# Compressed interaction network over gathered embeddings with a top MLP

A Trainium2 kernel in raw Bass, and a series of changes to it. Each change is traced through the code, then its result is given.

The kernel works through eight batch tiles of 128 rows: GPSIMD gathers 24 embeddings per row, and the vector engine splits them into three bf16 parts that the tensor engine transposes and the scalar engine copies into x0parts. For each work item a field chunk is spread over up to 128 rows, either by selector matmuls into one of two PSUM buffers or by broadcast DMA into one of three spread_in buffers; the vector engine multiplies it by x1 or common, and the tensor engine contracts the product three steps later (two in the prologue) into acc2 or acc1. Side rounds listed in SIDE pass through the single PSUM bank misc: the transposes of parts and x2, the x0t extraction, and the gram matmuls, each copied out by the scalar engine. Counting semaphores such as pairs_done, main_done, spread_ready, common_done, misc_ready and misc_free order the engines. After the last tile, gram is folded with w2 and a three-layer MLP writes y.

## The inputs

The reference program's inputs, by name, type and shape:

~~~text
dense_ctx: float32 [1024, 16]
ids: int32 [1024, 24]
tbl_0: float32 [1000, 16]
tbl_1: float32 [125000, 16]
tbl_2: float32 [125000, 16]
tbl_3: float32 [1250, 16]
tbl_4: float32 [1000, 16]
tbl_5: float32 [12500, 16]
tbl_6: float32 [1250, 16]
tbl_7: float32 [12500, 16]
tbl_8: float32 [1000, 16]
tbl_9: float32 [1250, 16]
tbl_10: float32 [1000, 16]
tbl_11: float32 [1250, 16]
tbl_12: float32 [12500, 16]
tbl_13: float32 [1250, 16]
tbl_14: float32 [1000, 16]
tbl_15: float32 [1250, 16]
tbl_16: float32 [1250, 16]
tbl_17: float32 [12500, 16]
tbl_18: float32 [1000, 16]
tbl_19: float32 [125000, 16]
tbl_20: float32 [125000, 16]
tbl_21: float32 [125000, 16]
tbl_22: float32 [1250, 16]
tbl_23: float32 [125000, 16]
W_top1: float32 [208, 512]
b_top1: float32 [512]
W_top2: float32 [512, 256]
b_top2: float32 [256]
W_top3: float32 [256, 1]
L0_rec_W0: float32 [576, 64]
L0_rec_W1: float32 [1536, 64]
L0_rec_W2: float32 [1536, 64]
~~~

## The kernel

This version passes the check below.

~~~python
from contextlib import ExitStack
import numpy as np
import concourse.bass as bass
from concourse import mybir
F32 = mybir.dt.float32
BF16 = mybir.dt.bfloat16
I32 = mybir.dt.int32
ALU = mybir.AluOpType
ACT = mybir.ActivationFunctionType
AX_X = mybir.AxisListType.X
P = 128
B, F, D = 1024, 24, 16
H = 64
TILES = B // P
COLS = D * P
BLK = 512
HALF = 2 * BLK
PARTS = 3
FP = PARTS * F
N1 = 512
N2 = 256
JS = F // 2 + 1
J_CHUNK = P // F
L1_CHUNKS = -(-JS // J_CHUNK)
L1_ROWS = [F * min(J_CHUNK, JS - J_CHUNK * c) for c in range(L1_CHUNKS)]
COMMON_ROWS = J_CHUNK * F
L2_CHUNKS = F // 2
SEL_L2 = 0
SEL_L1 = SEL_L2 + L2_CHUNKS * P
SEL_COMMON = SEL_L1 + L1_CHUNKS * COMMON_ROWS
SEL_FIELDS = SEL_COMMON + COMMON_ROWS
SEL_COLS = SEL_FIELDS + F
L2_ITEMS = [("L2", c, h) for c in range(L2_CHUNKS) for h in range(2)]
L1_ITEMS = [[("L1", c, h) for c in range(L1_CHUNKS)] for h in range(2)]
L2_BEFORE, L2_BETWEEN = 14, 4
FULL = (L2_ITEMS[:L2_BEFORE] + L1_ITEMS[0] + L2_ITEMS[L2_BEFORE:L2_BEFORE + L2_BETWEEN] + L1_ITEMS[1]
        + L2_ITEMS[L2_BEFORE + L2_BETWEEN:])
PER_STEP = len(FULL)
FIRST_ITEMS = L1_ITEMS[0] + L1_ITEMS[1]
PRO = len(FIRST_ITEMS)
LAG = 3
PAIR_BUFS = 6
COMMON_AT = (11, 12)
DMA_CHUNKS = [c for c in range(L2_CHUNKS) if c % 4]
DMA_BUFS = 3
def by_dma(what):
    return what[0] == "L2" and what[1] in DMA_CHUNKS
def spread_list(items, commons):
    uses = []
    for n, what in enumerate(items):
        uses += [("common", h) for h in range(2) if commons and n == COMMON_AT[h]]
        if not by_dma(what):
            uses.append(("item", n))
    return uses
SPREADS = spread_list(FULL, True)
SPREADS_LAST = spread_list(L2_ITEMS, False)
SPLIT_AT = 5
SIDE = {4: ("x2t", 0), 5: ("x2t", 1), 7: ("xt", 0), 9: ("xt", 1), 10: ("gram", 0), 13: ("gram", 1),
        15: ("gram", 2), 16: ("gram", 3), 18: ("x0t", 0)}
SIDE_FIRST = {n: s for n, s in SIDE.items() if s[0] in ("xt", "x0t")}
SIDE_LAST = {n: s for n, s in SIDE.items() if s[0] != "xt"}
GK = 4
GROUPS = P // 8
NC = L2_CHUNKS + 1
def build_tower(nc, ids, tables, w0a, w0b, w1, w2, wt1a, wt1b, bt1, wt2, bt2, wt3, dense_t, sel_in,
                mask_in, ident_in, out):
    with ExitStack() as ctx:
        def sb(name, shape, dt=F32):
            return ctx.enter_context(nc.sbuf_tensor(name, shape, dt))
        def sem(name):
            return ctx.enter_context(nc.semaphore(name))
        sel = sb("sel", [FP, SEL_COLS], BF16)
        mask = sb("mask", [P, 8])
        ident = sb("ident", [P, P])
        ident_b = sb("ident_b", [P, P], BF16)
        w0_a = sb("w0_a", [COMMON_ROWS, L1_CHUNKS, H])
        w0_b = sb("w0_b", [COMMON_ROWS, L1_CHUNKS, H])
        w0 = sb("w0", [COMMON_ROWS, L1_CHUNKS, H])
        w1_sb = sb("w1_sb", [P, L2_CHUNKS, H])
        w2_sb = sb("w2_sb", [P, L2_CHUNKS, H])
        wt1a_sb = sb("wt1a_sb", [P, N1])
        wt1b_sb = sb("wt1b_sb", [H + D, N1])
        wt2_sb = sb("wt2_sb", [P, N1 // P, N2])
        wt3_sb = sb("wt3_sb", [P, N2 // P])
        bt1_sb = sb("bt1_sb", [P, N1 // P])
        bt2_sb = sb("bt2_sb", [P, N2 // P])
        ids_sb = sb("ids_sb", [P, TILES, F], I32)
        emb = [sb(f"emb{s}", [P, F * D]) for s in range(2)]
        rest = sb("rest", [P, F * D])
        parts = sb("parts", [P, D, FP], BF16)
        x0parts = [sb(f"x0parts{s}", [FP, COLS], BF16) for s in range(2)]
        common = sb("common", [COMMON_ROWS, COLS])
        x1 = [sb(f"x1_{s}", [P, COLS]) for s in range(2)]
        spread_in = [sb(f"spread_in{s}", [P, COLS]) for s in range(DMA_BUFS)]
        pairs = [sb(f"pairs{s}", [P, HALF]) for s in range(PAIR_BUFS)]
        x2 = sb("x2", [P, 2, BLK])
        x2t = sb("x2t", [P, GROUPS, H])
        x0diag = sb("x0diag", [P, GROUPS, 2, 8, NC])
        gram = sb("gram", [P, NC, B])
        z1 = sb("z1", [P, 2 * TILES, BLK // D])
        zin_b = sb("zin_b", [H + D, B])
        h2 = sb("h2", [P, N2 // P, B])
        y = sb("y", [1, B])
        def h1(m):
            return x1[m // 2][:, (m % 2) * B:(m % 2 + 1) * B]
        x0_dram = [nc.dram_tensor(f"x0_dram{s}", (F, COLS), F32).ap() for s in range(2)]
        spread = [ctx.enter_context(nc.psum_tensor(f"spread{s}", [P, HALF], F32)) for s in range(2)]
        acc2 = ctx.enter_context(nc.psum_tensor("acc2", [P, 2, BLK], F32))
        acc1 = ctx.enter_context(nc.psum_tensor("acc1", [P, BLK], F32))
        misc = ctx.enter_context(nc.psum_tensor("misc", [P, BLK], F32))
        misc_b = misc[0:FP, :].bitcast(BF16)
        const_in = sem("const_in")
        mlp_in = sem("mlp_in")
        ids_in = sem("ids_in")
        const_done = sem("const_done")
        gathered = [sem(f"gathered{s}") for s in range(2)]
        split_step = sem("split_step")
        misc_ready = sem("misc_ready")
        misc_free = sem("misc_free")
        spread_ready = sem("spread_ready")
        common_done = sem("common_done")
        x0_stored = [sem(f"x0_stored{s}") for s in range(2)]
        spread_landed = [sem(f"spread_landed{s}") for s in range(DMA_BUFS)]
        pairs_done = sem("pairs_done")
        main_done = sem("main_done")
        x1_done = sem("x1_done")
        z1_done = sem("z1_done")
        x2_done = sem("x2_done")
        z_ready = sem("z_ready")
        z_fold = sem("z_fold")
        z_copied = sem("z_copied")
        mlp_ready = sem("mlp_ready")
        mlp_done = sem("mlp_done")
        stored = sem("stored")
        def item(i, n):
            return PRO + PER_STEP * i + n
        def uses_of(i):
            return SPREADS if has_next(i) else SPREADS_LAST
        def spread_number(i, use):
            return (2 + PRO) + len(SPREADS) * i + uses_of(i).index(use)
        def spread_slot(i, use):
            return uses_of(i).index(use) % 2
        def rounds(i):
            return 2 if isinstance(i, int) and i == 0 else 2 + len(SIDE_FIRST) + len(SIDE) * (i - 1)
        def side_of(i):
            if isinstance(i, int) and i == 0:
                return SIDE_FIRST
            if isinstance(i, int) and i == TILES - 1:
                return SIDE_LAST
            return SIDE
        def items_of(i):
            return L2_ITEMS if isinstance(i, int) and i == TILES - 1 else FULL
        def has_next(i):
            return not (isinstance(i, int) and i == TILES - 1)
        def has_last(i):
            return not (isinstance(i, int) and i == 0)
        def after(eng, s, value):
            if not (isinstance(value, int) and value <= 0):
                eng.wait_ge(s, value)
        def cols(h, half):
            return slice((2 * h + half) * BLK, (2 * h + half + 1) * BLK)
        def group_cols(t, k):
            return t[:, k * P:(k + 1) * P]
        def steps(eng, body):
            body(0, 0)
            with eng.Fori(0, (TILES - 2) // 2) as turn:
                body(turn * 2 + 1, 1)
                body(turn * 2 + 2, 0)
            body(TILES - 1, 1)
        block = ctx.enter_context(nc.Block())
        @block.sync
        def _(sp):
            sp.dma_start(ids_sb[:, :, :], ids.rearrange("(t p) f -> p t f", p=P)).then_inc(ids_in, 16)
            for dst, src in ((sel, sel_in), (ident, ident_in), (mask, mask_in), (w0_a, w0a), (w0_b, w0b),
                             (w1_sb, w1), (w2_sb, w2)):
                sp.dma_start(dst[:], src).then_inc(const_in, 16)
            for dst, src in ((wt1a_sb[:, :], wt1a), (wt1b_sb[:, :], wt1b), (wt2_sb[:, :, :], wt2), (wt3_sb[:, :], wt3),
                             (bt1_sb[:, :], bt1), (bt2_sb[:, :], bt2), (zin_b[H:H + D, :], dense_t)):
                sp.dma_start(dst, src).then_inc(mlp_in, 16)
            def load_spread(j, i, slot):
                c, buf = DMA_CHUNKS[j], j % DMA_BUFS
                items = items_of(i)
                if j >= DMA_BUFS:
                    sp.wait_ge(pairs_done, item(i, items.index(("L2", DMA_CHUNKS[j - DMA_BUFS], 1))) + 1)
                elif has_last(i):
                    sp.wait_ge(pairs_done, item(i, FULL.index(("L2", DMA_CHUNKS[j - DMA_BUFS], 1)) - PER_STEP) + 1)
                if j == 0:
                    sp.wait_ge(x0_stored[slot], (i - slot) * 8 + 16)
                for e in range(2):
                    sp.dma_start(spread_in[buf][e * H:(e + 1) * H, :],
                                 x0_dram[slot][2 * c + e:2 * c + e + 1, :].to_broadcast([H, COLS]))\
                        .then_inc(spread_landed[buf], 16)
            def body(i, slot):
                for j in range(len(DMA_CHUNKS)):
                    load_spread(j, i, slot)
            steps(sp, body)
            sp.wait_ge(mlp_done, 8 + 4 + 2)
            sp.dma_start(out.rearrange("b o -> o b"), y[:, :]).then_inc(stored, 16)
            sp.wait_ge(stored, 16)
        @block.gpsimd
        def _(pool):
            pool.wait_ge(ids_in, 16)
            for t in range(TILES):
                if t >= 2:
                    pool.wait_ge(split_step, 4 * (t - 1))
                e3 = emb[t % 2][:, :].rearrange("p (f d) -> p f d", f=F)
                for f in range(F):
                    pool.indirect_dma_start(
                        out=e3[:, f, :], out_offset=None, in_=tables[f],
                        in_offset=bass.IndirectOffsetOnAxis(ap=ids_sb[:, t, f:f + 1], axis=0),
                    ).then_inc(gathered[t % 2], 16)
        @block.vector
        def _(dve):
            dve.wait_ge(const_in, 16 * 7)
            dve.tensor_copy(ident_b[:, :], ident[:, :]).then_inc(const_done, 1)
            dve.tensor_tensor(w0[:, :, :], w0_a[:, :, :], w0_b[:, :, :], ALU.add).then_inc(const_done, 1)
            for k in range(GROUPS):
                last = dve.tensor_copy(x0diag[:, k, :, :, L2_CHUNKS],
                                       mask[:, :].rearrange("p (a b) -> p a b", a=1).to_broadcast([P, 2, 8]))
            last.then_inc(const_done, 1)
            def split(t, slot, before):
                src = emb[slot][:, :].rearrange("p (f d) -> p d f", f=F)
                r = rest[:, :].rearrange("p (d f) -> p d f", f=F)
                dve.wait_ge(gathered[slot], (t - slot) * (8 * F) + 16 * F)
                after(dve, misc_ready, before)
                dve.tensor_copy(parts[:, :, 0:F], src).then_inc(split_step, 1)
                dve.wait_ge(split_step, 4 * t + 1)
                dve.tensor_tensor(r, src, parts[:, :, 0:F], ALU.subtract).then_inc(split_step, 1)
                dve.wait_ge(split_step, 4 * t + 2)
                dve.tensor_copy(parts[:, :, F:2 * F], r).then_inc(split_step, 1)
                dve.wait_ge(split_step, 4 * t + 3)
                dve.tensor_tensor(parts[:, :, 2 * F:3 * F], r, parts[:, :, F:2 * F], ALU.subtract)\
                    .then_inc(split_step, 1)
            def product(number, what, source, slot, buf):
                layer, c, h = what
                rows = P if layer == "L2" else L1_ROWS[c]
                other = x1[slot] if layer == "L2" else common
                after(dve, main_done, number - PAIR_BUFS + 1)
                dve.tensor_tensor(pairs[buf][0:rows, :], source[0:rows, :],
                                  other[0:rows, h * HALF:(h + 1) * HALF], ALU.mult).then_inc(pairs_done, 1)
            def sum_x1(tile, h):
                dve.tensor_reduce(z1[:, bass.ds(tile * 2 + h, 1), :].rearrange("p a (k r) -> p (a k) r", r=8),
                                  acc1[:, :].rearrange("p (k d r) -> p k r d", d=D, r=8),
                                  AX_X, ALU.add).then_inc(z1_done, 1)
            split(0, 0, 0)
            for n, what in enumerate(FIRST_ITEMS):
                dve.wait_ge(common_done, what[2] + 1)
                if n == 5:
                    dve.wait_ge(x1_done, 1)
                dve.wait_ge(spread_ready, 2 + n + 1)
                product(n, what, spread[n % 2], 0, n % PAIR_BUFS)
                if n == 5:
                    sum_x1(0, 0)
            z_at0 = [n for n, w in enumerate(FULL) if w[0] == "L1" and w[2] == 0][-1] + LAG + 3
            def body(i, slot):
                for n, what in enumerate(items_of(i)):
                    layer, c, h = what
                    if n == SPLIT_AT and has_next(i):
                        split(i + 1, 1 - slot, last_transposes(i))
                    if c == 0 and layer == "L2":
                        dve.wait_ge(x1_done, 2 * i + h + 1)
                    if c == 0 and layer == "L1":
                        dve.wait_ge(common_done, 2 * (i + 1) + h + 1)
                    if n == z_at0 and has_next(i):
                        dve.wait_ge(x1_done, 2 * (i + 1) + 1)
                    if by_dma(what):
                        j = DMA_CHUNKS.index(c)
                        source = spread_in[j % DMA_BUFS][:, h * HALF:(h + 1) * HALF]
                        landed = len(DMA_CHUNKS) // DMA_BUFS * i + j // DMA_BUFS + 1
                        dve.wait_ge(spread_landed[j % DMA_BUFS], 32 * landed)
                    else:
                        source = spread[spread_slot(i, ("item", n))]
                        dve.wait_ge(spread_ready, spread_number(i, ("item", n)) + 1)
                    product(item(i, n), what, source, slot, n % PAIR_BUFS)
                    if n == 1:
                        sum_x1(i, 1)
                    if n == z_at0 and has_next(i):
                        sum_x1(i + 1, 0)
            def last_transposes(i):
                if isinstance(i, int) and i == 0:
                    return 2
                order = [s for _, s in sorted(SIDE.items())]
                done = order.index(("xt", 1)) + 1
                if isinstance(i, int) and i == 1:
                    return 2 + 2
                return rounds(i) - len(SIDE) + done
            steps(dve, body)
        @block.scalar
        def _(act):
            def copy(dst, src):
                return act.activation(dst, src, ACT.Copy)
            def take(number, what, slot, i):
                kind, r = what
                act.wait_ge(misc_ready, number + 1)
                if kind == "xt":
                    copy(x0parts[1 - slot][:, :].rearrange("p (k d r) -> p d k r", d=D, r=8)[:, r * 8:(r + 1) * 8],
                         misc_b.rearrange("p (d k r) -> p d k r", d=8, r=8)).then_inc(misc_free, 1)
                elif kind == "x0t":
                    x0 = misc[:, 0:GROUPS * F].rearrange("p (k e c) -> p k e c", k=GROUPS, e=2)
                    for b in range(8):
                        last = act.activation(x0diag[:, :, :, b, 0:L2_CHUNKS], x0, ACT.Copy, scale=mask[:, b:b + 1])
                    last.then_inc(misc_free, 1)
                elif kind == "x2t":
                    copy(x2t[:, r * 8:(r + 1) * 8, :].rearrange("p (e k) h -> p k e h", e=2),
                         misc[:, :].rearrange("p (k e h) -> p k e h", k=4, e=2)).then_inc(misc_free, 1)
                else:
                    at = (i - 1) * P + r * GK * 8
                    copy(gram[:, :, bass.ds(at, GK * 8)],
                         misc[:, 0:GK * 8 * NC].rearrange("p (b c) -> p c b", c=NC)).then_inc(misc_free, 1)
            def take_common(number, buf, h, tile, slot):
                if h == 0:
                    after(act, x0_stored[1 - slot], (tile - 1 + slot) * 8)
                act.wait_ge(spread_ready, number + 1)
                copy(common[:, h * HALF:(h + 1) * HALF], spread[buf][0:COMMON_ROWS, :]).then_inc(common_done, 1)
                if h == 1:
                    act.wait_ge(common_done, 2 * tile + 2)
                    act.dma_start(x0_dram[slot], common[0:F, :]).then_inc(x0_stored[slot], 16)
            def take_x1(last_item, h, slot):
                act.wait_ge(main_done, last_item + 1)
                for half in range(2):
                    for dup in range(2):
                        last = copy(x1[slot][dup * H:(dup + 1) * H, cols(h, half)], acc1[half * H:(half + 1) * H, :])
                last.then_inc(x1_done, 1)
            def take_x2(last_item, h):
                act.wait_ge(main_done, last_item + 1)
                copy(x2[:, h, :], acc2[:, h, :]).then_inc(x2_done, 1)
            act.wait_ge(const_in, 16 * 7)
            take(0, ("xt", 0), 1, 0)
            take(1, ("xt", 1), 1, 0)
            for h in range(2):
                take_common(h, h, h, 0, 0)
            for h in range(2):
                take_x1(3 * h + 2, h, 0)
            def last_l1(h):
                return [n for n, w in enumerate(FULL) if w[0] == "L1" and w[2] == h][-1]
            def body(i, slot):
                side = side_of(i)
                if has_last(i):
                    take_x2(item(i, -2), 0)
                    take_x2(item(i, -1), 1)
                at = {}
                rnd = 0
                for n in range(len(items_of(i)) + LAG):
                    if n in side:
                        take(rounds(i) + rnd, side[n], slot, i)
                        rnd += 1
                    if has_next(i):
                        for h in range(2):
                            if n == COMMON_AT[h]:
                                use = ("common", h)
                                take_common(spread_number(i, use), spread_slot(i, use), h, i + 1, 1 - slot)
                        for h in range(2):
                            if n == last_l1(h) + LAG:
                                take_x1(item(i, last_l1(h)), h, 1 - slot)
            steps(act, body)
            act.wait_ge(main_done, item(TILES - 1, len(L2_ITEMS)))
            for h in range(2):
                copy(x2[:, h, :], acc2[:, h, :]).then_inc(x2_done, 1)
            base = rounds(TILES - 1) + len(SIDE_LAST)
            for r, what in enumerate([("x2t", 0), ("x2t", 1)] + [("gram", r) for r in range(4)]):
                take(base + r, what, 0, TILES)
            act.wait_ge(z1_done, 2 * TILES)
            for half in range(2):
                copy(zin_b[0:H, :].rearrange("p (t e b) -> p e t b", e=2, b=BLK // D)[:, half],
                     z1[half * H:(half + 1) * H, :, :]).then_inc(z_copied, 1)
            act.wait_ge(z_fold, 1)
            for b in range(2):
                copy(gram[H:P, L2_CHUNKS, b * BLK:(b + 1) * BLK], acc1[b * H:(b + 1) * H, :]).then_inc(z_copied, 1)
            for n in range(8):
                m, b = n // 2, n % 2
                act.wait_ge(mlp_ready, n + 1)
                if n == 0:
                    act.wait_ge(mlp_in, 16 * 7)
                act.activation(h1(m)[:, b * BLK:(b + 1) * BLK], spread[n % 2][:, 0:BLK], ACT.Relu,
                               bias=bt1_sb[:, m:m + 1]).then_inc(mlp_done, 1)
            for n in range(4):
                m, b = n // 2, n % 2
                act.wait_ge(mlp_ready, 8 + n + 1)
                act.activation(h2[:, m, b * BLK:(b + 1) * BLK], spread[n % 2][:, 0:BLK], ACT.Relu,
                               bias=bt2_sb[:, m:m + 1]).then_inc(mlp_done, 1)
            for b in range(2):
                act.wait_ge(mlp_ready, 12 + b + 1)
                copy(y[:, b * BLK:(b + 1) * BLK], spread[b][0:1, 0:BLK]).then_inc(mlp_done, 1)
        @block.tensor
        def _(pe):
            def spread_x0(first, rows, src, h, ring):
                for half in range(2):
                    last = pe.matmul(spread[ring][0:rows, half * BLK:(half + 1) * BLK], sel[:, first:first + rows],
                                     src[:, cols(h, half)], start=True, stop=True)
                last.then_inc(spread_ready, 1)
            def spread_item(what, x0, x0_next, ring):
                layer, c, h = what
                if layer == "L2":
                    spread_x0(SEL_L2 + c * P, P, x0, h, ring)
                else:
                    spread_x0(SEL_L1 + c * COMMON_ROWS, L1_ROWS[c], x0_next, h, ring)
            def contract(number, what, tile, buf):
                layer, c, h = what
                if c == 0 and layer == "L2":
                    after(pe, x2_done, 2 * (tile - 1) + h + 1)
                if c == 0 and layer == "L1":
                    after(pe, z1_done, 2 * tile + h)
                pe.wait_ge(pairs_done, number + 1)
                chunks = L2_CHUNKS if layer == "L2" else L1_CHUNKS
                for half in range(2):
                    rows = P if layer == "L2" else L1_ROWS[c]
                    w = w1_sb[:, c, :] if layer == "L2" else w0[0:rows, c, :]
                    acc = acc2[half * H:(half + 1) * H, h, :] if layer == "L2" else acc1[half * H:(half + 1) * H, :]
                    last = pe.matmul(acc, w, pairs[buf][0:rows, half * BLK:(half + 1) * BLK],
                                     start=(c == 0), stop=(c == chunks - 1))
                last.then_inc(main_done, 1)
            def side_waits(number, what, i):
                after(pe, misc_free, number)
                if what[0] == "x2t":
                    pe.wait_ge(x2_done, 2 * i)
            def side_round(number, what, slot, i):
                kind, r = what
                if kind == "xt":
                    pe.wait_ge(split_step, 4 * (i + 1) + 4)
                    for d in range(8):
                        last = pe.transpose(misc_b[:, d * P:(d + 1) * P], parts[:, r * 8 + d, :], ident_b[:, :])
                elif kind == "x0t":
                    for k in range(GROUPS):
                        last = pe.matmul(misc[:, k * F:(k + 1) * F], group_cols(x0parts[slot][:, :], k),
                                         sel[:, SEL_FIELDS:SEL_FIELDS + F], start=True, stop=True)
                elif kind == "x2t":
                    for k in range(4):
                        last = pe.transpose(misc[:, k * P:(k + 1) * P], group_cols(x2[:, r, :], k), ident[:, :])
                else:
                    for k in range(GK):
                        for e in range(2):
                            last = pe.matmul(misc[e * H:(e + 1) * H, k * 8 * NC:(k + 1) * 8 * NC],
                                             x2t[:, r * GK + k, :], x0diag[:, r * GK + k, e, :, :],
                                             start=True, stop=True)
                last.then_inc(misc_ready, 1)
            pe.wait_ge(const_done, 3)
            side_round(0, ("xt", 0), 1, -1)
            side_waits(1, ("xt", 1), -1)
            side_round(1, ("xt", 1), 1, -1)
            pe.wait_ge(misc_free, 2)
            for h in range(2):
                spread_x0(SEL_COMMON, COMMON_ROWS, x0parts[0], h, h)
            for n, what in enumerate(FIRST_ITEMS):
                if n < 2:
                    pe.wait_ge(common_done, n + 1)
                else:
                    pe.wait_ge(pairs_done, n - 1)
                spread_item(what, None, x0parts[0], n % 2)
                if n >= 2:
                    contract(n - 2, FIRST_ITEMS[n - 2], 0, (n - 2) % PAIR_BUFS)
            for n in range(PRO - 2, PRO):
                contract(n, FIRST_ITEMS[n], 0, n % PAIR_BUFS)
            def body(i, slot):
                side = side_of(i)
                items = items_of(i)
                rnd = 0
                uses = uses_of(i)
                for n, what in enumerate(items):
                    late = n in side and side[n][0] == "x2t"
                    if n in side:
                        side_waits(rounds(i) + rnd, side[n], i)
                        if not late:
                            side_round(rounds(i) + rnd, side[n], slot, i)
                    todo = [("common", h) for h in range(2) if has_next(i) and n == COMMON_AT[h]]
                    todo += [] if by_dma(what) else [("item", n)]
                    for use in todo:
                        q = uses.index(use)
                        if q < 2 and not has_last(i):
                            pe.wait_ge(pairs_done, item(i, q - 2) + 1)
                        elif q < 2:
                            pe.wait_ge(pairs_done, item(i, SPREADS[q - 2][1] - PER_STEP) + 1)
                        elif uses[q - 2][0] == "item":
                            pe.wait_ge(pairs_done, item(i, uses[q - 2][1]) + 1)
                        else:
                            pe.wait_ge(common_done, 2 + 2 * i + uses[q - 2][1] + 1)
                        buf = spread_slot(i, use)
                        if use[0] == "common":
                            if use[1] == 0:
                                order = [s for _, s in sorted(side.items())]
                                pe.wait_ge(misc_free, rounds(i) + order.index(("xt", 1)) + 1)
                            spread_x0(SEL_COMMON, COMMON_ROWS, x0parts[1 - slot], use[1], buf)
                        else:
                            spread_item(what, x0parts[slot], x0parts[1 - slot], buf)
                    if n >= LAG:
                        old = items[n - LAG]
                        contract(item(i, n - LAG), old, i if old[0] == "L2" else i + 1, (n - LAG) % PAIR_BUFS)
                    elif has_last(i):
                        contract(item(i, n - LAG), FULL[n - LAG], i - 1, (n - LAG) % PAIR_BUFS)
                    if late:
                        side_round(rounds(i) + rnd, side[n], slot, i)
                    rnd += n in side
            steps(pe, body)
            count = len(L2_ITEMS)
            for n in range(count - LAG, count):
                contract(item(TILES - 1, n), L2_ITEMS[n], TILES - 1, n % PAIR_BUFS)
            pe.wait_ge(x2_done, 2 * TILES)
            base = rounds(TILES - 1) + len(SIDE_LAST)
            side_waits(base, ("x2t", 0), TILES)
            side_round(base, ("x2t", 0), 0, TILES)
            side_waits(base + 1, ("x2t", 1), TILES)
            side_round(base + 1, ("x2t", 1), 0, TILES)
            pe.wait_ge(misc_free, base + 2)
            for r in range(4):
                side_waits(base + 2 + r, ("gram", r), TILES)
                side_round(base + 2 + r, ("gram", r), 0, TILES)
            pe.wait_ge(misc_free, base + 6)
            for c in range(L2_CHUNKS):
                for b in range(2):
                    last = pe.matmul(acc1[b * H:(b + 1) * H, :], w2_sb[:, c, :], gram[:, c, b * BLK:(b + 1) * BLK],
                                     start=(c == 0), stop=(c == L2_CHUNKS - 1))
            last.then_inc(z_fold, 1)
            pe.wait_ge(mlp_in, 16 * 7)
            pe.wait_ge(z_copied, 4)
            for n in range(8):
                m, b = n // 2, n % 2
                if n >= 2:
                    pe.wait_ge(mlp_done, n - 1)
                bank = spread[n % 2][:, 0:BLK]
                pe.matmul(bank, wt1b_sb[:, m * P:(m + 1) * P], zin_b[:, b * BLK:(b + 1) * BLK], start=True, stop=False)
                pe.matmul(bank, wt1a_sb[:, m * P:(m + 1) * P], gram[:, L2_CHUNKS, b * BLK:(b + 1) * BLK],
                          start=False, stop=True).then_inc(mlp_ready, 1)
            pe.wait_ge(mlp_done, 8)
            for n in range(4):
                m, b = n // 2, n % 2
                if n >= 2:
                    pe.wait_ge(mlp_done, 8 + n - 1)
                for k in range(N1 // P):
                    last = pe.matmul(spread[n % 2][:, 0:BLK], wt2_sb[:, k, m * P:(m + 1) * P],
                                     h1(k)[:, b * BLK:(b + 1) * BLK], start=(k == 0), stop=(k == N1 // P - 1))
                last.then_inc(mlp_ready, 1)
            pe.wait_ge(mlp_done, 12)
            for b in range(2):
                for k in range(N2 // P):
                    last = pe.matmul(spread[b][0:1, 0:BLK], wt3_sb[:, k:k + 1], h2[:, k, b * BLK:(b + 1) * BLK],
                                     start=(k == 0), stop=(k == N2 // P - 1))
                last.then_inc(mlp_ready, 1)
def selectors():
    sel = np.zeros((PARTS, F, SEL_COLS), mybir.dt.np(BF16))
    for c in range(L2_CHUNKS):
        for m in range(P):
            sel[:, 2 * c + m // H, SEL_L2 + c * P + m] = 1
    for c in range(L1_CHUNKS):
        for m in range(L1_ROWS[c]):
            sel[:, (m % F + J_CHUNK * c + m // F) % F, SEL_L1 + c * COMMON_ROWS + m] = 1
    for m in range(COMMON_ROWS):
        sel[:, m % F, SEL_COMMON + m] = 1
    for m in range(F):
        sel[:, 2 * (m % L2_CHUNKS) + m // L2_CHUNKS, SEL_FIELDS + m] = 1
    return sel.reshape(FP, SEL_COLS)
def layer1_rows(w):
    w = w.reshape(F, F, H)
    a = np.zeros((L1_CHUNKS, J_CHUNK, F, H), w.dtype)
    b = np.zeros((L1_CHUNKS, J_CHUNK, F, H), w.dtype)
    for j in range(JS):
        for f in range(F):
            g = (f + j) % F
            a[j // J_CHUNK, j % J_CHUNK, f] = w[f, g]
            if 0 < j < F // 2:
                b[j // J_CHUNK, j % J_CHUNK, f] = w[g, f]
    return [np.ascontiguousarray(x.reshape(L1_CHUNKS, COMMON_ROWS, H).transpose(1, 0, 2)) for x in (a, b)]
def kernel(**inputs):
    import concourse.bacc as bacc
    from concourse.bass_utils import run_bass_kernel_spmd
    x = {k: np.asarray(v) for k, v in inputs.items()}
    w0a, w0b = layer1_rows(x["L0_rec_W0"])
    wt1 = x["W_top1"]
    group = np.arange(P)[:, None] % 8 == np.arange(8)[None, :]
    arrays = {
        "ids": x["ids"],
        "w0a": w0a,
        "w0b": w0b,
        "w1": x["L0_rec_W1"].reshape(L2_CHUNKS, P, H).transpose(1, 0, 2),
        "w2": x["L0_rec_W2"].reshape(L2_CHUNKS, P, H).transpose(1, 0, 2),
        "wt1a": wt1[H:3 * H],
        "wt1b": np.concatenate([wt1[0:H], wt1[3 * H:]]),
        "bt1": x["b_top1"].reshape(N1 // P, P).T,
        "wt2": x["W_top2"].reshape(N1 // P, P, N2).transpose(1, 0, 2),
        "bt2": x["b_top2"].reshape(N2 // P, P).T,
        "wt3": x["W_top3"].reshape(N2 // P, P).T,
        "dense_t": x["dense_ctx"].T,
        "sel": selectors(),
        "mask": group.astype(np.float32),
        "ident": np.eye(P, dtype=np.float32),
    }
    for f in range(F):
        arrays[f"tbl_{f}"] = x[f"tbl_{f}"]
    arrays = {k: np.ascontiguousarray(v) for k, v in arrays.items()}
    nc = bacc.Bacc("TRN2", target_bir_lowering=False, num_devices=1)
    ap = {k: nc.dram_tensor(f"in_{k}", v.shape, mybir.dt.from_np(v.dtype), kind="ExternalInput").ap()
          for k, v in arrays.items()}
    out = nc.dram_tensor("out_y", (B, 1), F32, kind="ExternalOutput").ap()
    build_tower(nc, ap["ids"], [ap[f"tbl_{f}"] for f in range(F)], ap["w0a"], ap["w0b"], ap["w1"],
                ap["w2"], ap["wt1a"], ap["wt1b"], ap["bt1"], ap["wt2"], ap["bt2"], ap["wt3"], ap["dense_t"],
                ap["sel"], ap["mask"], ap["ident"], out)
    got = run_bass_kernel_spmd(nc, [{f"in_{k}": v for k, v in arrays.items()}], core_ids=[0])
    return got.results[0]["out_y"]
~~~

## The check

Each version is built for the chip and then run in the instruction-level simulator with its race detector on. The run must end, and the outputs must be finite and agree with the reference within bounds. A version can fail by a data race (a PSUM bank conflict among them), a semaphore race, a deadlock, NaN or inf, wrong values, a read of memory that it has not written, or a refusal by the build. The simulator fills memory that was never written with NaN and refuses most reads of bytes that still belong to an earlier tile.

## Change 1, to the kernel above

~~~diff
--- before.py
+++ after.py
@@ -55,8 +55,8 @@
 SPREADS = spread_list(FULL, True)
 SPREADS_LAST = spread_list(L2_ITEMS, False)
 SPLIT_AT = 5
-SIDE = {4: ("x2t", 0), 5: ("x2t", 1), 7: ("xt", 0), 9: ("xt", 1), 10: ("gram", 0), 13: ("gram", 1),
-        15: ("gram", 2), 16: ("gram", 3), 18: ("x0t", 0)}
+SIDE = {5: ("x2t", 0), 6: ("x2t", 1), 7: ("xt", 0), 8: ("xt", 1), 10: ("gram", 0), 12: ("gram", 1),
+        13: ("gram", 2), 15: ("gram", 3), 17: ("x0t", 0)}
 SIDE_FIRST = {n: s for n, s in SIDE.items() if s[0] in ("xt", "x0t")}
 SIDE_LAST = {n: s for n, s in SIDE.items() if s[0] != "xt"}
 GK = 4
@@ -93,7 +93,7 @@
         x1 = [sb(f"x1_{s}", [P, COLS]) for s in range(2)]
         spread_in = [sb(f"spread_in{s}", [P, COLS]) for s in range(DMA_BUFS)]
         pairs = [sb(f"pairs{s}", [P, HALF]) for s in range(PAIR_BUFS)]
-        x2 = sb("x2", [P, 2, BLK])
+        x2 = sb("x2", [H, COLS])
         x2t = sb("x2t", [P, GROUPS, H])
         x0diag = sb("x0diag", [P, GROUPS, 2, 8, NC])
         gram = sb("gram", [P, NC, B])
@@ -301,8 +301,8 @@
                         last = act.activation(x0diag[:, :, :, b, 0:L2_CHUNKS], x0, ACT.Copy, scale=mask[:, b:b + 1])
                     last.then_inc(misc_free, 1)
                 elif kind == "x2t":
-                    copy(x2t[:, r * 8:(r + 1) * 8, :].rearrange("p (e k) h -> p k e h", e=2),
-                         misc[:, :].rearrange("p (k e h) -> p k e h", k=4, e=2)).then_inc(misc_free, 1)
+                    copy(x2t[:, r * 8:(r + 1) * 8, :], misc[:, :].rearrange("p (k h) -> p k h", k=8))\
+                        .then_inc(misc_free, 1)
                 else:
                     at = (i - 1) * P + r * GK * 8
                     copy(gram[:, :, bass.ds(at, GK * 8)],
@@ -323,7 +323,9 @@
                 last.then_inc(x1_done, 1)
             def take_x2(last_item, h):
                 act.wait_ge(main_done, last_item + 1)
-                copy(x2[:, h, :], acc2[:, h, :]).then_inc(x2_done, 1)
+                for half in range(2):
+                    last = copy(x2[:, cols(h, half)], acc2[half * H:(half + 1) * H, h, :])
+                last.then_inc(x2_done, 1)
             act.wait_ge(const_in, 16 * 7)
             take(0, ("xt", 0), 1, 0)
             take(1, ("xt", 1), 1, 0)
@@ -355,7 +357,9 @@
             steps(act, body)
             act.wait_ge(main_done, item(TILES - 1, len(L2_ITEMS)))
             for h in range(2):
-                copy(x2[:, h, :], acc2[:, h, :]).then_inc(x2_done, 1)
+                for half in range(2):
+                    last = copy(x2[:, cols(h, half)], acc2[half * H:(half + 1) * H, h, :])
+                last.then_inc(x2_done, 1)
             base = rounds(TILES - 1) + len(SIDE_LAST)
             for r, what in enumerate([("x2t", 0), ("x2t", 1)] + [("gram", r) for r in range(4)]):
                 take(base + r, what, 0, TILES)
@@ -424,8 +428,9 @@
                         last = pe.matmul(misc[:, k * F:(k + 1) * F], group_cols(x0parts[slot][:, :], k),
                                          sel[:, SEL_FIELDS:SEL_FIELDS + F], start=True, stop=True)
                 elif kind == "x2t":
-                    for k in range(4):
-                        last = pe.transpose(misc[:, k * P:(k + 1) * P], group_cols(x2[:, r, :], k), ident[:, :])
+                    for k in range(8):
+                        last = pe.transpose(misc[:, k * H:(k + 1) * H], group_cols(x2[:, :], r * 8 + k),
+                                            ident[0:H, 0:H])
                 else:
                     for k in range(GK):
                         for e in range(2):
~~~

The change stores x2 as 64 rows by COLS, transposes it in eight 64-row blocks per round, copies misc to x2t in straight order, and moves several SIDE rounds. Two things are to be checked: whether each column group of x2 reaches the x2t slot that the gram matmuls pair with x0diag, and whether the scalar and tensor engines meet the moved rounds in one order without a wait cycle.

`acc2[half * H:(half + 1) * H, h, :]` holds columns from (2h + half) * 512 on, and each copy puts them at `x2[:, cols(h, half)]`, the same columns on rows 0:64. Round r transposes group r * 8 + k into block k of misc, and the copy moves block k to x2t slot r * 8 + k. Slot g therefore holds columns from 128g on, which the gram matmuls pair with `x0diag[:, r * GK + k, e, :, :]` of the same group. All eight transposes read rows 0:64 of both operands, so they share one row tile. x2_done still rises once per h, after the second copy.

SIDE keeps its order, so round numbers agree on both engines. The x2t waits at steps 5 and 6 need copies that follow contracts issued at steps 1 and 2. At step 12 both engines handle gram 1 before common 1, with common 0 already spread at step 11. Round gram 3 at step 15 waits for gram 2, taken after common 1, which step 12 spread; x0t at 17 precedes `take_x1` at 19. Each wait names work issued earlier, so no circle closes.

Verdict: it passes the check.

Result: the version passed the check.

## Change 2, to the kernel above

~~~diff
--- before.py
+++ after.py
@@ -41,7 +41,7 @@
 LAG = 3
 PAIR_BUFS = 6
 COMMON_AT = (11, 12)
-DMA_CHUNKS = [c for c in range(L2_CHUNKS) if c % 4]
+DMA_CHUNKS = [1, 3, 5, 7, 9, 11]
 DMA_BUFS = 3
 def by_dma(what):
     return what[0] == "L2" and what[1] in DMA_CHUNKS
@@ -301,8 +301,8 @@
                         last = act.activation(x0diag[:, :, :, b, 0:L2_CHUNKS], x0, ACT.Copy, scale=mask[:, b:b + 1])
                     last.then_inc(misc_free, 1)
                 elif kind == "x2t":
-                    copy(x2t[:, r * 8:(r + 1) * 8, :].rearrange("p (e k) h -> p k e h", e=2),
-                         misc[:, :].rearrange("p (k e h) -> p k e h", k=4, e=2)).then_inc(misc_free, 1)
+                    copy(x2t[:, r * 8:(r + 1) * 8, :], misc[:, :].rearrange("p (k h) -> p k h", k=8))\
+                        .then_inc(misc_free, 1)
                 else:
                     at = (i - 1) * P + r * GK * 8
                     copy(gram[:, :, bass.ds(at, GK * 8)],
@@ -424,8 +424,10 @@
                         last = pe.matmul(misc[:, k * F:(k + 1) * F], group_cols(x0parts[slot][:, :], k),
                                          sel[:, SEL_FIELDS:SEL_FIELDS + F], start=True, stop=True)
                 elif kind == "x2t":
-                    for k in range(4):
-                        last = pe.transpose(misc[:, k * P:(k + 1) * P], group_cols(x2[:, r, :], k), ident[:, :])
+                    for k in range(8):
+                        rows = slice(k // 4 * H, (k // 4 + 1) * H)
+                        last = pe.transpose(misc[:, k * H:(k + 1) * H], group_cols(x2[rows, r, :], k % 4),
+                                            ident[rows, rows])
                 else:
                     for k in range(GK):
                         for e in range(2):
~~~

The change spreads six L2 chunks by DMA instead of nine, and transposes x2 in eight 64-row blocks per round that are copied straight from misc to x2t. Two things are to be checked: whether transposes from rows 0:64 and 64:128 of x2 never write the one bank of misc at the same time, and whether every reuse of a spread buffer waits for its previous reader.

In the new loop `rows` is 0:64 for k = 0 to 3 and 64:128 for k = 4 to 7, and both `x2[rows, r, :]` and `ident[rows, rows]` start there. These are two row tiles of the PE array, which can run concurrently. Each transpose writes 64 fp32 columns on all 128 partitions of misc, a [P, BLK] tensor of 2 KiB per partition: one bank. The Trainium skill, "PSUM — Partial Sum Buffer", says different row tiles may not access one bank at the same time and that software must synchronise them. Between k = 3 and k = 4 the loop has no wait; only k = 7 posts misc_ready. The two writes to misc are unordered, first at step 4 of body 1, since SIDE_FIRST has no x2t.

The spread buffers are in order. SPREADS has 20 uses, and use q waits for the reader of use q - 2. Six DMA chunks over three spread_in buffers make `DMA_CHUNKS[j - DMA_BUFS]` the previous chunk of the same buffer, also across tiles. The collision in misc alone decides.

Verdict: it fails with a data race.

Result: the version failed with a data race.

~~~text
PsumBankConflict: PSUM bank conflict (core 0): PE WRITE(misc) and the earlier PE WRITE(misc) both use PSUM bank 7, partitions 0-31, and nothing orders them: the earlier instruction is PE instruction #190 and engine PE is only synchronized with PE instructions through #180. PSUM collision: two Tensor Engine matmuls from different row tiles (stationary operands at SBUF partitions 0 and 64, tiling mode 64x128) write the same PSUM bank quadrant (partitions 0-127 and 0-127) without ordering. The PE array runs different row tiles of one tiling mode concurrently; on trn2 this is NRT error 1004 (PSUM_COLLISION) at 4 or more fp32 columns per matmul and silently wrong sums at 1-2 columns. Order the two with a semaphore wait, or put them on different banks. (neuron-cc's scheduler fences such pairs, in a pass concourse does not run; Tile serializes the accesses to each PSUM bank.)
[cut]
~~~

## Change 3, to the kernel above

~~~diff
--- before.py
+++ after.py
@@ -424,8 +424,10 @@
                         last = pe.matmul(misc[:, k * F:(k + 1) * F], group_cols(x0parts[slot][:, :], k),
                                          sel[:, SEL_FIELDS:SEL_FIELDS + F], start=True, stop=True)
                 elif kind == "x2t":
-                    for k in range(4):
-                        last = pe.transpose(misc[:, k * P:(k + 1) * P], group_cols(x2[:, r, :], k), ident[:, :])
+                    for k in range(8):
+                        rows = slice(k // 4 * H, (k // 4 + 1) * H)
+                        last = pe.transpose(misc[:, k * H:(k + 1) * H], group_cols(x2[rows, r, :], k % 4),
+                                            ident[rows, rows])
                 else:
                     for k in range(GK):
                         for e in range(2):
~~~

The change replaces the four 128-row transposes of x2 in each x2t round by eight 64-row transposes into consecutive 64-column blocks of misc, leaving the copy to x2t as it is. Two things are to be checked: whether transposes from the two row halves of x2 never write the bank of misc at the same time, and whether the blocks lie in the order that the x2t copy reads.

For k = 0 to 3 the transposes read `x2[rows, r, :]` and `ident[rows, rows]` from partition 0, and for k = 4 to 7 from partition 64. The Trainium skill, "TensorE: Matmul & The Clock Gate", takes the row tile from the operands' start partition and lets tiles in distinct row groups run concurrently; order of start and end does not keep them apart. All eight write misc, one 2 KiB bank, on all 128 partitions. No wait stands between k = 3 and k = 4, and misc_ready is posted only by k = 7. Row tile 64 can thus write the bank while row tile 0 still writes it, which is a PSUM collision on the chip too. Body 1 meets it at step 4, its first x2t round.

The blocks now lie straight: block k holds group r * 8 + k. The copy still sends block 2k + e to slot r * 8 + 4e + k, so slot 1 would get group 2. This second fault comes later, because `take` waits on misc_ready, after both transposes. The unordered writes to misc are met first.

Verdict: it fails with a data race.

Result: the version failed with a data race.

~~~text
PsumBankConflict: PSUM bank conflict (core 0): PE WRITE(misc) and the earlier PE WRITE(misc) both use PSUM bank 7, partitions 0-31, and nothing orders them: the earlier instruction is PE instruction #176 and engine PE is only synchronized with PE instructions through #168. PSUM collision: two Tensor Engine matmuls from different row tiles (stationary operands at SBUF partitions 0 and 64, tiling mode 64x128) write the same PSUM bank quadrant (partitions 0-127 and 0-127) without ordering. The PE array runs different row tiles of one tiling mode concurrently; on trn2 this is NRT error 1004 (PSUM_COLLISION) at 4 or more fp32 columns per matmul and silently wrong sums at 1-2 columns. Order the two with a semaphore wait, or put them on different banks. (neuron-cc's scheduler fences such pairs, in a pass concourse does not run; Tile serializes the accesses to each PSUM bank.)
[cut]
~~~
